# A change to a kernel

A Trainium2 kernel in raw Bass. Each change is traced through the code before it is run; then its result is given, and at the end why.

## The inputs

The reference program's inputs, by name, type and shape:

~~~text
x: float32 [50000, 128]
src: int32 [25000]
dst: int32 [25000]
edge_attr_64: float32 [25000, 64]
L0_gnn_W: float32 [128, 128]
L0_gnn_b: float32 [128]
L1_gnn_w1: float32 [320, 128]
L1_gnn_b1: float32 [128]
L1_gnn_w2: float32 [128, 128]
L1_gnn_b2: float32 [128]
L1_gnn_wg: float32 [320, 128]
L1_gnn_bg: float32 [128]
L1_gnn_wu: float32 [256, 128]
L1_gnn_bu: float32 [128]
~~~

## The kernel

This version passes the check below. Parts that the changes do not touch are left out, as marked.

~~~python
import numpy as np
import concourse.bass as bass
from concourse import mybir
from contextlib import ExitStack
F32, I32, F16, BF16 = mybir.dt.float32, mybir.dt.int32, mybir.dt.float16, mybir.dt.bfloat16
ALU, ACT = mybir.AluOpType, mybir.ActivationFunctionType
def gnn_kernel(nc, x, src, dst, edge_attr, W, b, w1, b1, w2, b2, wg, bg, wu, bu, out):
    P = 128
    N, D = x.shape
    E = src.shape[0]
    DE = edge_attr.shape[1]
    K = P - 2
    GT = 4
    T_REAL = -(-E // K)
    T = -(-T_REAL // (2 * GT)) * 2 * GT
    G = T // GT
    STEPS = G // 2
    R = 5
    RSTEPS = G // R
    assert RSTEPS * R == G
    SLOTS = T * P
    LAST_ROWS = E - (T_REAL - 1) * K
    NODE_GROUP = GT * P
    NG = -(-N // NODE_GROUP)
    NG_LAST_P = (N - (NG - 1) * NODE_GROUP) // GT
    PAIRS = NG // 2
    assert NG % 2 == 0 and 2 * STEPS == PAIRS + 1 and (N - (NG - 1) * NODE_GROUP) % GT == 0
    HI = -(-N // P)
# ... lines 29 to 32 left out
    EPS = 1e-5
# ... lines 34 to 40 left out
    x1_tab = dram("x1_tab", (SLOTS + N, D), F32)
    def slots_of(tab, g):
        return tab[bass.ds(g * (GT * P), GT * P), :].rearrange("(t s) d -> s t d", s=P)
    def nodes_of(tab, g, base=0, parts=P):
        return tab[bass.ds(g * NODE_GROUP + base, parts * GT), :].rearrange("(p j) d -> p (j d)", j=GT)
    ctx = ExitStack()
    with ctx:
        def sb(name, shape, dt=F32):
            return ctx.enter_context(nc.sbuf_tensor(name, shape, dt))
        def sem(name):
            return ctx.enter_context(nc.semaphore(name))
        bank = [ctx.enter_context(nc.psum_tensor(f"bank{i}", [P, 512], F32)) for i in range(8)]
        ident = sb("ident", [P, P])
        before = sb("before", [P, P])
# ... lines 55 to 58 left out
        iota_h = sb("iota_h", [P, HI], F16)
# ... lines 60 to 65 left out
        w2sb, wux, wua = sb("w2sb", [P, D]), sb("wux", [P, D]), sb("wua", [P, D])
# ... lines 67 to 71 left out
        plain_h = sb("plain_h", [P, D])
# ... lines 73 to 77 left out
        rows = sb("rows", [P, 6, 2, P])
# ... lines 79 to 94 left out
        hi_i, hi_f, lo_f = sb("hi_i", [P, T], I32), sb("hi_f", [P, T]), sb("lo_f", [P, T])
        hot_lo, hot_hi = sb("hot_lo", [P, 2, GT, P], F16), sb("hot_hi", [P, 2, GT, HI], F16)
# ... lines 97 to 100 left out
        part = sb("part", [P, 2, T])
# ... lines 102 to 104 left out
        s_consts, s_mask0, s_load, s_idx_ld, s_chain = (sem(n) for n in ("s_consts", "s_mask0", "s_load", "s_idx_ld", "s_chain"))
        s_prefill, s_pe0, s_act0 = (sem(n) for n in ("s_prefill", "s_pe0", "s_act0"))
        s_wt = sem("s_wt")
        s_keys, s_tab = sem("s_keys"), sem("s_tab")
        s_hot, s_hot_used = sem("s_hot"), sem("s_hot_used")
        s_pool_turn = sem("s_pool_turn")
        s_act_turn = sem("s_act_turn")
        mark = {}
        room = sb("room", [P, 38 * GT * D])
        taken = [0, 0]
        def view(area, slots, *shape):
            lo = taken[area]
            taken[area] += slots
            assert taken[area] <= 38
            v_ = room[:, lo * GT * D:(lo + slots) * GT * D]
            if shape[0] == "rows":
                return v_.rearrange("p (u e) -> p u e", u=slots)
            if shape[0] == "tiles":
                return v_.rearrange("p (t d) -> p t d", d=D)
            return v_.rearrange("p (u t d) -> p u t d", u=slots, t=GT)
        xs, axs = view(0, 2, "groups"), view(0, 2, "groups")
        tabs = sb("tabs", [P, 2, GT, 2])
        ids_h, ids_a, ids_c = (sb(f"ids_{n}", [P, 2, GT], I32) for n in "hac")
# ... lines 128 to 142 stand in the diff
        sA_xs, sA_tab = ([sem(f"a_{n}{u}") for u in range(2)] for n in ("xs", "tab"))
        s_carry0, s_carry1, s_cst0, s_cst1, s_cpe0, s_cpe1 = (sem(n) for n in ("s_carry0", "s_carry1", "s_cst0", "s_cst1", "s_cpe0", "s_cpe1"))
        AT = (0, 1, 0, 1, 2)
        bx1, bz, bh = view(1, R, "groups"), view(1, R, "groups"), view(1, R, "groups")
        baT = view(1, 3, "rows")
        bS, bxs, bxd = view(1, R, "groups"), view(1, R, "groups"), view(1, R, "groups")
        bkey = view(1, R, "rows")
        sB = {n: sem("b_" + n) for n in ("ids", "S", "A", "Aev", "O", "h", "z", "x1")}
        sB_xs, sB_key, sB_xd, sB_st = ([sem(f"b_{n}{u}") for u in range(R)] for n in ("xs", "key", "xd", "st"))
        cxs, cxd, cea = sb("cxs", [P, 2, GT, D]), sb("cxd", [P, 2, GT, D]), sb("cea", [P, 2, GT, DE])
        turned = sb("turned", [P, 4, GT * P])
        csT, cdT, ceT = turned[:, 0:2, :], turned[:, 2:4, :], sb("ceT", [DE, 2, GT * P])
        per = 2 * GT * P
# ... lines 156 to 158 left out
        sC = {n: sem("c_" + n) for n in ("ids", "cfl", "T", "sT", "dT", "eT", "H", "h", "G", "g", "M", "m", "part", "partev")}
        sC_xs, sC_xd, sC_ea, sC_st = ([sem(f"c_{n}{u}") for u in range(2)] for n in ("xs", "xd", "ea", "st"))
        dms, dkey, dS, dxd, daT, dh, dz, dout = bxs, bkey, bS, bxd, baT, bh, bz, bx1
        dxT = turned[:, 0:3, :]
        sD = {n: sem("d_" + n) for n in ("ids", "S", "A", "Aev", "T", "Tev", "O", "h", "z", "out")}
        sD_ms, sD_key, sD_xd, sD_st = ([sem(f"d_{n}{u}") for u in range(R)] for n in ("ms", "key", "xd", "st"))
        block = ctx.enter_context(nc.Block())
        def steps(eng, body, count=STEPS):
            body(0)
# ... lines 168 to 175 stand in the diff
        def back3(u):
            return next(d for d in range(1, R + 1) if AT[(u - d) % R] == AT[u])
        class Chain:
            def __init__(self, eng, semaphore, share=0):
# ... lines 180 to 200 stand in the diff
            link = prep.link
            nc.vector.memset(dst_i[:, :, :], int(NO_KEY))
            nc.vector.memset(src_i[:, :, :], 0)
# ... lines 204 to 211 left out
            link(nc.vector.memset(rows[:, :, :, :], 0.0))
# ... lines 213 to 280 left out
            nc.vector.tensor_scalar(idx_out[:, :], cols[:, QB, :], SKIP, None, ALU.add)
            inv_sqrt(prep, rdst[:, :], tmp_c[:, :], half_c[:, :], scr_c[:, :])
            link(nc.vector.tensor_tensor(rdst[:, :], rdst[:, :], valid[:, :], ALU.mult))
# ... lines 284 to 286 left out
            nc.vector.tensor_scalar(bias3[:, :, :], bias_part[:, :, :], third_m[:, 0:1], None, ALU.mult)
            link(nc.vector.tensor_tensor(bias_rest[:, :, :], bias_in[:, :, :], bias_part[:, :, :], ALU.subtract))
            for n in (1, 2):
                link(nc.vector.tensor_copy(bias_part[:, :, :], bias_rest[:, :, :]))
                for w in range(4):
                    nc.vector.scalar_tensor_tensor(bias3[:, w, :], bias_part[:, w, :], third_m[:, n:n + 1], bias3[:, w, :], ALU.mult, ALU.add)
                link(nc.vector.tensor_tensor(bias_rest[:, :, :], bias_rest[:, :, :], bias_part[:, :, :], ALU.subtract))
            v.wait_ge(s_wt, 1)
# ... lines 295 to 310 stand in the diff
                return ins
            def normalize(nm, at, dest, z, n):
                for t in range(n):
# ... lines 314 to 365 stand in the diff
            nc.vector.tensor_scalar(tab[:, 4, :], tab[:, 0, :], 1.0, None, ALU.max)
            link(nc.vector.tensor_scalar(tab[:, 7, :], node_i[:, :], float(SLOTS), None, ALU.add))
            inv_sqrt(prep, tab[:, 5, :], tab[:, 4, :], tab[:, 8, :], tab[:, 6, :])
            v.wait_ge(s_pe0, 5)
            link(nc.vector.tensor_copy(tab[:, 1, :], bank[6][:, 0:HI]))
            link(nc.vector.tensor_tensor_scan(tab[:, 2, :], ones[:, 0:HI], tab[:, 1, :], 0.0, ALU.mult, ALU.add))
            link(nc.vector.tensor_tensor(tab[:, 3, :], tab[:, 2, :], tab[:, 1, :], ALU.subtract))
            link(nc.vector.tensor_tensor(tab[:, 3, :], tab[:, 3, :], bank[5][:, 0:HI], ALU.add))
            link(nc.vector.tensor_scalar(tab_i[:, :], tab[:, 3, :], 0.5 - K / 2, 1.0 / K, ALU.add, ALU.mult))
            link(nc.vector.tensor_copy(tab[:, 6, :], tab_i[:, :]))
            link(nc.vector.scalar_tensor_tensor(tab[:, 3, :], tab[:, 6, :], float(P - K), tab[:, 3, :], ALU.mult, ALU.add))
            link(nc.vector.tensor_tensor(tab[:, 6, :], tab[:, 3, :], tab[:, 7, :], ALU.subtract))
            link(nc.vector.scalar_tensor_tensor(tab[:, 6, :], tab[:, 0, :], 0.0, tab[:, 6, :], ALU.is_gt, ALU.mult))
            link(nc.vector.tensor_tensor(tab[:, 6, :], tab[:, 6, :], tab[:, 7, :], ALU.add))
# ... lines 380 to 383 left out
            for w in range(2):
                nc.vector.tensor_copy(tab_out[:, 0:full, :, w], bank[4 + w][:, 0:full * P].rearrange("p (c l) -> p c l", c=full))
# ... lines 386 to 395 stand in the diff
                    if not first(s):
                        v.wait_ge(sA["part"], g - 1)
                    nc.vector.tensor_copy(idx_x1[:, bass.ds(g * GT, GT)], tabs[:, u, :, 1])
                    chain.link(nc.vector.tensor_tensor(weight0[0:K, bass.ds(g * GT, GT)], tabs[0:K, u, :, 0],
                                                       rdst[0:K, bass.ds(g * GT, GT)], ALU.mult))
                    nc.vector.tensor_tensor(flw[:, u, :, :], firstlast[:, bass.ds(g * GT, GT), :],
# ... lines 402 to 408 stand in the diff
                nc.vector.tensor_tensor(chain_a[:, 0, 1:T], lk, wh[:, 0:T - 1], ALU.mult)
                nc.vector.tensor_tensor(chain_b[:, 0, 1:T], lk, part[:, 1, 0:T - 1], ALU.mult)
                nc.vector.tensor_tensor(chain_a[:, 1, 0:T - 1], lk, wh[:, 1:T], ALU.mult)
                link(nc.vector.tensor_tensor(chain_b[:, 1, 0:T - 1], lk, part[:, 0, 1:T], ALU.mult))
                nc.vector.tensor_tensor_scan(carry[:, 0, 1:T], chain_a[:, 0, 1:T], chain_b[:, 0, 1:T], 0.0, ALU.mult, ALU.add)
                link(nc.vector.tensor_tensor_scan(carry[:, 1, 0:T - 1][:, ::-1], chain_a[:, 1, 0:T - 1][:, ::-1],
                                                  chain_b[:, 1, 0:T - 1][:, ::-1], 0.0, ALU.mult, ALU.add))
                v.sem_inc(s_cpe, 1)
                v.wait_ge(s_cpe, 2)
                nc.vector.tensor_copy(carry_rows[:, :, :, :].rearrange("p a c d -> p (a c d)"), bank[6][:, :]).then_inc(s_carry, 1)
            carries(sA["partev"], s_cpe0, s_carry0)
            def select(S, keys, weights, s, u, s_key, s_used, s_out):
# ... lines 421 to 423 left out
                for t in range(GT):
                    at = g * GT + t
# ... lines 426 to 428 left out
            def edge_layer(keys, S, weights, xd, h, z, dest, sem_of, s_key, s_xd, xd_count, s_st, st_count, s_done):
                def residual(s, u):
# ... lines 431 to 434 left out
                    nc.vector.tensor_tensor(z[:, u, :, :], xd[:, u, :, :], h[:, u, :, :], ALU.add).then_inc(sem_of["z"], 1)
# ... lines 436 to 438 left out
                def step(s, ahead=True):
# ... lines 440 to 448 left out
                    if behind:
                        chain.link(statistics(s - 1, R - 1))
                        sums(norm_e, 0, R * GT)
                        for u in range(R):
                            if not (isinstance(s, int) and s == 1):
                                v.wait_ge(s_st[u], st_count * (s - 1))
                            normalize(norm_e, u * GT, dest[:, u, :, :], z[:, u, :, :], GT).then_inc(s_done, 1)
# ... lines 456 to 461 left out
            chain = Chain(v, sem("s_chain_b"), share=16)
            edge_layer(bkey, bS, weight0, bxd, bh, bz, bx1, sB, sB_key, sB_xd, 64, sB_st, 16, sB["x1"])
            def product_c(g, u, n):
# ... lines 465 to 468 left out
                nc.vector.scalar_tensor_tensor(cm[:, u, :, :].rearrange("p t d -> p (t d)"), cg[:, u, :, :].rearrange("p t d -> p (t d)"),
                                               1.0, bank[5][:, :], ALU.add, ALU.mult).then_inc(sC["m"], 1)
            def step_c(s):
                for u in range(2):
                    g = s * 2 + u
                    if not first(s):
                        v.wait_ge(sC["part"], g - 1)
                    nc.vector.tensor_tensor(cfl[:, u, :, :], firstlast[:, bass.ds(g * GT, GT), :],
                                            weight1[:, bass.ds(g * GT, GT)].unsqueeze(2).to_broadcast([P, GT, 2]),
                                            ALU.mult).then_inc(sC["cfl"], 1)
                    v.wait_ge(sC["T"], g + 1)
                    if not first(s):
                        v.wait_ge(sC["G"], g - 1)
# ... lines 482 to 490 left out
            product_c(G - 1, 1, STEPS - 1)
            carries(sC["partev"], s_cpe1, s_carry1)
            chain = Chain(v, sem("s_chain_d"), share=16)
            edge_layer(dkey, dS, weight1, dxd, dh, dz, dout, sD, sD_key, sD_xd, 16, sD_st, 64, sD["out"])
        @block.scalar
        def _(act):
            def turn():
                act.sem_inc(s_act_turn, 1)
            act.wait_ge(s_load, 16 * 15)
            nc.scalar.activation(plain_h[:, :], bias_in[:, B_B, :], ACT.Tanh).then_inc(s_act0, 1)
            def keep_part(g, u, s_part, s_partev, b0):
                act.wait_ge(s_part, g + 1)
# ... lines 503 to 529 stand in the diff
                nc.scalar.activation(bh[:, u, :, :].rearrange("p t d -> p (t d)"), bank[3 + AT[u]][:, :], ACT.Tanh).then_inc(sB["h"], 1)
            def step_b(s):
                for u in range(R):
                    g = s * R + u
                    act.wait_ge(sB["A"], g + 1)
                    free(act, sB["O"], g, back3(u))
                    nc.scalar.activation(baT[:, AT[u], :], bank[AT[u]][:, :], ACT.Copy).then_inc(sB["Aev"], 1)
                    if not (first(s) and u == 0):
# ... lines 538 to 540 left out
            with act.Fori(2, RSTEPS) as s:
                step_b(s)
            tanh_b(G - 1, R - 1)
            def gates_c(g, u):
# ... lines 545 to 548 left out
                nc.scalar.activation(chT[:, u, :], bank[3][:, :], ACT.Silu, bias=b1c[:, 0:1]).then_inc(sC["h"], 1)
                act.wait_ge(sC["G"], g + 1)
                if not early:
                    act.wait_ge(sC["m"], g - 1)
                nc.scalar.activation(cg[:, u, :, :].rearrange("p t d -> p (t d)"), bank[4][:, :], ACT.Tanh, scale=0.5).then_inc(sC["g"], 1)
            def step_c(s):
                for u in range(2):
                    g = s * 2 + u
                    act.wait_ge(sC["T"], g + 1)
                    if not first(s):
                        act.wait_ge(sC["G"], g - 1)
                    nc.scalar.activation(csT[:, u, :], bank[0][:, :], ACT.Copy).then_inc(sC["sT"], 1)
                    nc.scalar.activation(ceT[:, u, :], bank[2][0:DE, :], ACT.Copy).then_inc(sC["eT"], 1)
# ... lines 562 to 572 left out
            def silu_d(g, u):
                act.wait_ge(sD["O"], g + 1)
                free(act, sD["z"], g, R)
                nc.scalar.activation(dh[:, u, :, :].rearrange("p t d -> p (t d)"), bank[6 + u % 2][:, :], ACT.Silu).then_inc(sD["h"], 1)
            def step_d(s):
                for u in range(R):
# ... lines 579 to 581 left out
                    nc.scalar.activation(dxT[:, AT[u], :], bank[3 + AT[u]][:, :], ACT.Copy).then_inc(sD["Tev"], 1)
                    act.wait_ge(sD["A"], g + 1)
                    nc.scalar.activation(daT[:, AT[u], :], bank[AT[u]][:, :], ACT.Copy).then_inc(sD["Aev"], 1)
# ... lines 585 to 592 left out
        def _(pe):
            mm = nc.tensor.matmul
            def transpose(dest, src_, parts=P):
                return nc.tensor.transpose(dest, src_, ident[0:parts, 0:parts])
# ... lines 597 to 600 left out
            for c in range(2):
                for n, col in enumerate((scan_lo[:, c, K - 1:K], scan_hi[:, c, 0:1], tile_flags[:, c, 0:1], tile_flags[:, c, 1:2])):
                    at = (n % 2) * 2 * P + c * P
# ... lines 604 to 609 left out
            mm(bank[3][:, :], ones[0:1, 0:P], line[0:1, 2:4, :].rearrange("o a b -> o (a b)"), start=True, stop=True).then_inc(s_pe0, 1)
            pe.wait_ge(s_chain, mark["rows"])
            for n in range(6):
                transpose(bank[n][:, 0:P], rows[:, n, 0, :])
                ins = transpose(bank[n][:, P:T], rows[0:T - P, n, 1, :], T - P)
            ins.then_inc(s_pe0, 1)
            mm(bank[7][:, 0:HI], zerosb[:, 0:P], zerosb[:, 0:HI], start=True, stop=False)
            pe.wait_ge(s_chain, mark["weights"])
            def bias_mm(dest, n):
# ... lines 619 to 648 stand in the diff
            mm(bank[6][:, 0:HI], ones[:, 0:P], tab[:, 0, :], start=True, stop=True).then_inc(s_pe0, 1)
            pe.wait_ge(s_chain, mark["tab"])
            for c in range(HC):
                n = min(P, HI - c * P)
                for w, q in enumerate((5, 6)):
# ... lines 654 to 662 stand in the diff
                    pe.wait_ge(sA["flw"], g + 1)
                    if not first(s):
                        pe.wait_ge(sA["partev"], g - 1)
# ... lines 666 to 672 stand in the diff
                    for c in range(2):
                        ins = transpose(bank[6][:, (2 * a + c) * P:(2 * a + c + 1) * P], carry[:, a, c * P:(c + 1) * P])
                ins.then_inc(s_cpe, 1)
            carry_mm(s_cpe0)
            def out_b(g, u):
# ... lines 678 to 681 left out
                for t in range(GT):
                    ins = mm(o[:, tile_at(t)], baT[:, AT[u], tile_at(t)], WT[:, :], start=False, stop=t == GT - 1)
                ins.then_inc(sB["O"], 1)
# ... lines 685 to 700 left out
            pe.wait_ge(sB["h"], G)
# ... lines 702 to 718 left out
            def messages_c(g, u):
# ... lines 720 to 726 left out
                mm(bank[3][:, :], w1e[:, :], ceT[:, u, :], start=False, stop=True).then_inc(sC["H"], 1)
# ... lines 728 to 734 left out
                ins.then_inc(sC["G"], 1)
# ... lines 736 to 742 left out
            def part_c(g, u):
                pe.wait_ge(sC["m"], g + 1)
                pe.wait_ge(sC["cfl"], g + 1)
                if not (isinstance(g, int) and g < 2):
                    pe.wait_ge(sC["partev"], g - 1)
                for t in range(GT):
                    ins = mm(bank[6 + u][:, 2 * t:2 * t + 2], cm[:, u, t, :], cfl[:, u, t, :], start=t == 0, stop=t == GT - 1)
                ins.then_inc(sC["part"], 1)
# ... lines 751 to 766 left out
            pe.wait_ge(sC["partev"], G)
            carry_mm(s_cpe1)
            def out_d(g, u):
                pe.wait_ge(sD["Tev"], g + 1)
# ... lines 771 to 777 left out
                ins.then_inc(sD["O"], 1)
# ... lines 779 to 800 left out
        def _(sp):
# ... lines 802 to 808 left out
            with nc.allow_non_contiguous_dma(reason="one key per tile"):
                pairs = ((prev_i[1:P, 0:1], K - 1, P - 1), (prev_i[0:C1_TILES, 1:2], P * K - 1, C1_TILES),
                         (next_i[:, 0:1], K, P), (next_i[0:C1_TILES - 1, 1:2], (P + 1) * K, C1_TILES - 1))
                for tile, at, n in pairs:
                    sp.dma_start(tile, dst[at:at + (n - 1) * K + 1].unsqueeze(1)[::K, :]).then_inc(s_idx_ld, 16)
            for tile, ap in ((Wsb[:, :], W), (w1s[:, :], w1[0:D, :]), (w1d[:, :], w1[D:2 * D, :]), (w1e[:, :], w1[2 * D:, :]),
                             (wgs[:, :], wg[0:D, :]), (wgd[:, :], wg[D:2 * D, :]), (wge[:, :], wg[2 * D:, :]),
                             (w2sb[:, :], w2), (wux[:, :], wu[0:D, :]), (wua[:, :], wu[D:, :]),
                             (b1c[:, :], b1.unsqueeze(1))):
                sp.dma_start(tile, ap).then_inc(s_load, 16)
            for n, ap in ((B_B, b), (B_B2, b2), (B_BG, bg), (B_BU, bu)):
                sp.dma_start(bias_in[:, n, :], ap.unsqueeze(0).to_broadcast([P, D])).then_inc(s_load, 16)
# ... lines 821 to 855 stand in the diff
                         tab_out[:, 0:full, :, :].rearrange("p c l w -> p c (l w)")).then_inc(s_tab, 16)
            sp.dma_start(node_tab[full * P * P:HI * P, :].rearrange("(p l) w -> p (l w)", l=P),
                         tab_out[0:HI - full * P, full, :, :].rearrange("p l w -> p (l w)")).then_inc(s_tab, 16)
            for u in range(2):
                sp.wait_ge(sH_st[u], 16 * STEPS)
            def load_a(s, u):
# ... lines 862 to 881 stand in the diff
                    sp.dma_start(src_feat.rearrange("(t s) d -> t s d", s=P)[c * P:c * P + n, K + side, :],
                                 carry_rows[0:n, side, c, :]).then_inc(s_cst0, 16)
            sp.wait_ge(s_cst0, 64)
            sp.wait_ge(s_keys, 32)
            def load_b(s, u):
                g = s * R + u
                free(sp, sB["S"], g, R)
                sp.dma_start(bkey[:, u, :], key_rows[bass.ds(g * GT, GT), :].rearrange("t s -> (t s)").unsqueeze(0)
                             .to_broadcast([P, GT * P])).then_inc(sB_key[u], 16)
                free(sp, sB["A"], g, R)
                sp.dma_start(bxs[:, u, :, :], slots_of(src_feat, g)).then_inc(sB_xs[u], 16)
            def store_b(s, u):
                g = s * R + u
                sp.wait_ge(sB["x1"], g + 1)
                sp.dma_start(slots_of(x1_tab, g), bx1[:, u, :, :]).then_inc(sB_st[u], 16)
# ... lines 897 to 910 left out
            def load_c(s, u):
# ... lines 912 to 914 left out
                sp.dma_start(cxd[:, u, :, :], slots_of(x1_tab, g)).then_inc(sC_xd[u], 16)
                at = g * (GT * K)
                if isinstance(g, int) and g == G - 1:
                    full = T_REAL - 1 - g * GT
                    sp.dma_start(cea[0:K, u, 0:full, :],
                                 edge_attr[at:at + full * K, :].rearrange("(t i) d -> i t d", i=K)).then_inc(sC_ea[u], 16)
                    sp.dma_start(cea[0:LAST_ROWS, u, full, :], edge_attr[at + full * K:E, :]).then_inc(sC_ea[u], 16)
                else:
                    sp.dma_start(cea[0:K, u, :, :],
                                 edge_attr[bass.ds(at, GT * K), :].rearrange("(t i) d -> i t d", i=K)).then_inc(sC_ea[u], 16)
# ... lines 925 to 941 left out
            for u in range(2):
                sp.wait_ge(sC_st[u], 16 * STEPS)
# ... lines 944 to 949 left out
            def load_d(s, u):
                g = s * R + u
                free(sp, sD["S"], g, R)
                sp.dma_start(dkey[:, u, :], key_rows[bass.ds(g * GT, GT), :].rearrange("t s -> (t s)").unsqueeze(0)
                             .to_broadcast([P, GT * P])).then_inc(sD_key[u], 16)
                free(sp, sD["A"], g, R)
                sp.dma_start(dms[:, u, :, :], slots_of(messages, g)).then_inc(sD_ms[u], 16)
            def load_residual_d(s, u):
                g = s * R + u
                free(sp, sD["z"], g, R)
                sp.dma_start(dxd[:, u, :, :], slots_of(x1_tab, g)).then_inc(sD_xd[u], 16)
# ... lines 961 to 974 left out
        def _(pool):
# ... lines 976 to 984 left out
            nc.gpsimd.affine_select(out=before[:, :], in_=ones[:, 0:P], pattern=[[1, P]], compare_op=ALU.is_gt,
                                    fill=0.0, base=0, channel_multiplier=-1).then_inc(s_consts, 1)
            def turn():
                pool.sem_inc(s_pool_turn, 1)
            def take_ids(ids, idx, s, u, s_ids, n=2):
                g = s * n + u
                nc.gpsimd.tensor_copy(ids[:, u, :], idx[:, bass.ds(g * GT, GT)]).then_inc(s_ids, 1)
                pool.wait_ge(s_ids, g + 1)
                turn()
            def gather(dest, table, ids, u, t, s_done):
                nc.gpsimd.indirect_dma_start(dest, None, table, bass.IndirectOffsetOnAxis(ap=ids[:, u, t:t + 1], axis=0)
                                             ).then_inc(s_done, 16)
            pool.wait_ge(s_chain, mark["deg"])
            def step_h(s):
                for u in range(2):
                    if not first(s):
                        pool.wait_ge(sH_st[u], 16 * s)
                        turn()
                    take_ids(ids_h, idx_src, s, u, s_hids)
                    for t in range(GT):
                        gather(xs[:, u, t, :], x[:, :], ids_h, u, t, sH_xs[u])
            steps(pool, step_h)
            pool.wait_ge(s_tab, 32)
            def step_a(s):
                for u in range(2):
                    if not first(s):
                        pool.wait_ge(sA["flw"], s * 2 + u - 1)
                        turn()
                    take_ids(ids_a, idx_src, s, u, sA["ids"])
                    for t in range(GT):
                        gather(tabs[:, u, t, :], node_tab[:, :], ids_a, u, t, sA_tab[u])
            steps(pool, step_a)
            def step_b(s):
                for u in range(R):
                    if not first(s):
                        pool.wait_ge(sB["z"], s * R + u - R + 1)
                        turn()
                    take_ids(ids_b, idx_dst, s, u, sB["ids"], R)
                    for t in range(GT):
                        gather(bxd[:, u, t, :], x[:, :], ids_b, u, t, sB_xd[u])
# ... lines 1025 to 1031 stand in the diff
                        pool.wait_ge(sC["T"], s * 2 + u - 1)
                        turn()
                    take_ids(ids_c, idx_x1, s, u, sC["ids"])
# ... lines 1035 to 1041 stand in the diff
                        pool.wait_ge(sD_st[u], 64 * s)
                        turn()
                    take_ids(ids_d, idx_out, s, u, sD["ids"], R)
                    pool.wait_ge(sD["out"], s * R + u + 1)
                    turn()
                    for t in range(GT):
                        nc.gpsimd.indirect_dma_start(out[:, :], bass.IndirectOffsetOnAxis(ap=ids_d[:, u, t:t + 1], axis=0),
                                                     dout[:, u, t, :], None, bounds_check=N - 1, oob_is_err=False
                                                     ).then_inc(sD_st[u], 16)
            steps(pool, step_d, RSTEPS)
# ... lines 1052 to 1067 left out
~~~

## The check

Each version is built for the chip and then run in the instruction-level simulator with its race detector on. The run must end, and the outputs must be finite and agree with the reference within bounds. A version can fail by a data race, a semaphore race, a deadlock, NaN or inf, wrong values, a read of memory that it has not written, or a refusal by the build. The simulator fills memory that was never written with NaN and refuses most reads of bytes that still belong to an earlier tile. The race detector takes semaphore waits and drains, with what follows from them, as order. Queue order serves between TensorE's matmuls and transposes, except in the row-tile case below; on another engine it does not order a compute instruction's write after an earlier compute instruction's read, whatever the distance. It also counts as data races, when nothing orders them, two engines on one PSUM bank and 32-partition quadrant, reads included; two matmuls from different row tiles of one tiling mode into one bank and quadrant; and two Pool instructions in which different Q7 cores both read or both write the same 16 partitions, the cores being counted from each operand's start partition. A wait on an engine's compute instruction covers its earlier compute instructions. Most reads of SBUF or PSUM bytes last written under another tensor's name are refused, padding included.

## Change 1, to the kernel above

~~~diff
--- before.py
+++ after.py
@@ -128,15 +128,17 @@
         ids_b, ids_d = (sb(f"ids_{n}", [P, R, GT], I32) for n in "bd")
         flw = sb("flw", [P, 2, GT, 2])
         PT = 2 * GT
-        nx, nz, nx1, nh, nout = (view(0, 2, "tiles") for _ in range(5))
-        nx1T = view(0, 2, "rows")
+        nx, nz, nx1, nh, nz2, nout = ([view(0, 2, "tiles") for _ in range(2)] for _ in range(6))
+        nx1T = [view(0, 2, "rows") for _ in range(2)]
         class Norm:
             def __init__(self, name, n):
                 self.st = sb(name + "_st", [P, n, 6])
                 self.tmp = sb(name + "_tmp", [P, 4, n])
                 self.mean, self.var, self.mhalf, self.rstd = (sb(name + t, [P, n]) for t in ("_mean", "_var", "_mhalf", "_rstd"))
+        shift_n = sb("shift_n", [P, 2 * PT])
         norm_n, norm_e = Norm("norm_n", 2 * PT), Norm("norm_e", R * GT)
-        sN = {n: sem("n_" + n) for n in ("nx", "z1", "x1", "T", "Tev", "O", "h", "z2", "out", "x1st", "outst")}
+        sN = {n: sem("n_" + n) for n in ("z1", "norm", "x1", "T", "Tev", "O", "h", "z2", "out")}
+        sN_x, sN_x1st, sN_outst = ([sem(f"n_{n}_{q}") for q in range(2)] for n in ("x", "x1st", "outst"))
         sH_xs, sH_st = ([sem(f"h_{n}{u}") for u in range(2)] for n in ("xs", "st"))
         s_hids = sem("h_ids")
         sA = {n: sem("a_" + n) for n in ("ids", "flw", "part", "partev")}
@@ -168,8 +170,28 @@
             with eng.Fori(1, count - 1) as s:
                 body(s)
             body(count - 1)
+        assert STEPS % 2 == 1 and PAIRS == 2 * STEPS - 1
+        HALF = STEPS // 2
+        def steps_h(eng, body):
+            body(0, 0, 0)
+            body(1, 0, 1)
+            body(2, 1, 0)
+            with eng.Fori(1, HALF) as i:
+                body(i * 2 + 1, i, 1)
+                body(i * 2 + 2, i + 1, 0)
+        def steps_a(eng, body):
+            body(0, HALF, 1)
+            body(1, HALF + 1, 0)
+            body(2, HALF + 1, 1)
+            with eng.Fori(1, HALF - 1) as i:
+                body(i * 2 + 1, i + HALF + 1, 0)
+                body(i * 2 + 2, i + HALF + 1, 1)
+            body(STEPS - 2, 2 * HALF, 0)
+            body(STEPS - 1, 2 * HALF, 1)
         def first(s):
             return isinstance(s, int) and s == 0
+        def before_pair(k, n):
+            return isinstance(k, int) and k < n
         def free(eng, semaphore, g, back):
             if not (isinstance(g, int) and g < back):
                 eng.wait_ge(semaphore, g - back + 1)
@@ -180,21 +202,23 @@
                 self.eng, self.semaphore, self.share, self.base, self.used = eng, semaphore, share, 0, 0
             def begin(self, s):
                 self.base, self.used = s * self.share, 0
-            def link(self, ins):
+            def link(self, ins, beside=None, n=0):
                 self.used += 1
                 ins.then_inc(self.semaphore, 1)
+                if beside is not None:
+                    beside(n)
                 self.eng.wait_ge(self.semaphore, self.base + self.used)
             def end(self):
                 assert self.used <= self.share, self.used
                 if self.used < self.share:
                     self.eng.sem_inc(self.semaphore, self.share - self.used)
-        def inv_sqrt(chain, y, v_, mhalf, tmp):
+        def inv_sqrt(chain, y, v_, mhalf, tmp, beside=None, n=0):
             nc.vector.tensor_scalar(mhalf, v_, -0.5, None, ALU.mult)
-            chain.link(nc.vector.tensor_scalar(y.bitcast(I32), v_.bitcast(I32), -0.5, float(0x5F3759DF), ALU.mult, ALU.add))
-            for _ in range(3):
-                chain.link(nc.vector.tensor_tensor(tmp, y, y, ALU.mult))
-                chain.link(nc.vector.tensor_tensor(tmp, tmp, mhalf, ALU.mult))
-                chain.link(nc.vector.scalar_tensor_tensor(y, tmp, 1.5, y, ALU.add, ALU.mult))
+            chain.link(nc.vector.tensor_scalar(y.bitcast(I32), v_.bitcast(I32), -0.5, float(0x5F3759DF), ALU.mult, ALU.add), beside, n)
+            for i in range(3):
+                chain.link(nc.vector.tensor_tensor(tmp, y, y, ALU.mult), beside, n + 3 * i + 1)
+                chain.link(nc.vector.tensor_tensor(tmp, tmp, mhalf, ALU.mult), beside, n + 3 * i + 2)
+                chain.link(nc.vector.scalar_tensor_tensor(y, tmp, 1.5, y, ALU.add, ALU.mult), beside, n + 3 * i + 3)
         @block.vector
         def _(v):
             prep = Chain(v, s_chain)
@@ -295,16 +319,16 @@
             link(nc.vector.tensor_copy(WT[:, :], bank[6][:, 0:P]))
             mark["weights"] = prep.used
             v.wait_ge(s_act0, 1)
-            def sums(nm, lo, hi):
+            def sums(nm, lo, hi, beside=lambda i: None):
                 tmp, st = nm.tmp, nm.st
                 nc.vector.tensor_tensor(tmp[:, 0, lo:hi], st[:, lo:hi, 1], st[:, lo:hi, 4], ALU.add)
                 nc.vector.tensor_tensor(tmp[:, 1, lo:hi], st[:, lo:hi, 1], st[:, lo:hi, 4], ALU.subtract)
-                chain.link(nc.vector.tensor_tensor(tmp[:, 2, lo:hi], st[:, lo:hi, 2], st[:, lo:hi, 5], ALU.add))
+                chain.link(nc.vector.tensor_tensor(tmp[:, 2, lo:hi], st[:, lo:hi, 2], st[:, lo:hi, 5], ALU.add), beside, 0)
                 nc.vector.tensor_scalar(nm.mean[:, lo:hi], tmp[:, 0, lo:hi], 0.5, None, ALU.mult)
-                chain.link(nc.vector.scalar_tensor_tensor(tmp[:, 3, lo:hi], tmp[:, 1, lo:hi], D / 4.0, tmp[:, 1, lo:hi], ALU.mult, ALU.mult))
-                chain.link(nc.vector.tensor_tensor(tmp[:, 3, lo:hi], tmp[:, 3, lo:hi], tmp[:, 2, lo:hi], ALU.add))
-                chain.link(nc.vector.tensor_scalar(nm.var[:, lo:hi], tmp[:, 3, lo:hi], 1.0 / D, EPS, ALU.mult, ALU.add))
-                inv_sqrt(chain, nm.rstd[:, lo:hi], nm.var[:, lo:hi], nm.mhalf[:, lo:hi], tmp[:, 0, lo:hi])
+                chain.link(nc.vector.scalar_tensor_tensor(tmp[:, 3, lo:hi], tmp[:, 1, lo:hi], D / 4.0, tmp[:, 1, lo:hi], ALU.mult, ALU.mult), beside, 1)
+                chain.link(nc.vector.tensor_tensor(tmp[:, 3, lo:hi], tmp[:, 3, lo:hi], tmp[:, 2, lo:hi], ALU.add), beside, 2)
+                chain.link(nc.vector.tensor_scalar(nm.var[:, lo:hi], tmp[:, 3, lo:hi], 1.0 / D, EPS, ALU.mult, ALU.add), beside, 3)
+                inv_sqrt(chain, nm.rstd[:, lo:hi], nm.var[:, lo:hi], nm.mhalf[:, lo:hi], tmp[:, 0, lo:hi], beside, 4)
             def stats(nm, at, z, n):
                 for t in range(n):
                     ins = nc.vector.bn_stats(nm.st[:, at + t, :], z[:, t, :])
@@ -314,52 +338,53 @@
                     ins = nc.vector.tensor_scalar(dest[:, t, :], z[:, t, :], nm.mean[:, at + t:at + t + 1],
                                                   nm.rstd[:, at + t:at + t + 1], ALU.subtract, ALU.mult)
                 return ins
-            def nodes(k, k_first=False, k_last=False):
-                here, there = not k_last, not k_first
+            def nodes(j, q, here=True, beside=lambda i: None):
+                k = j * 2 + q
+                there = not before_pair(k, 2)
                 if here:
-                    v.wait_ge(sN["nx"], 32 * (k + 1))
+                    v.wait_ge(sN_x[q], 32 * (j + 1))
                     if there:
-                        v.wait_ge(sN["x1"], k)
-                    chain.link(nc.vector.tensor_tensor(nz[:, :, :], nx[:, :, :],
-                                                       plain_h[:, :].unsqueeze(1).to_broadcast([P, PT, D]), ALU.add))
-                    v.sem_inc(sN["z1"], 1)
-                    last = stats(norm_n, 0, nz, PT)
+                        v.wait_ge(sN["x1"], k - 1)
+                    nc.vector.tensor_tensor(nz[q], nx[q], plain_h[:, :].unsqueeze(1).to_broadcast([P, PT, D]),
+                                            ALU.add).then_inc(sN["z1"], 1)
                 if there:
-                    v.wait_ge(sN["h"], 2 * k)
-                    if not (isinstance(k, int) and k == 1):
-                        v.wait_ge(sN["out"], k - 1)
-                    chain.link(nc.vector.tensor_tensor(nh[:, :, :], nx1[:, :, :], nh[:, :, :], ALU.add))
-                    last = stats(norm_n, PT, nh, PT)
+                    v.wait_ge(sN["h"], 2 * (k - 1))
+                    if not before_pair(k, 4):
+                        v.wait_ge(sN["out"], k - 3)
+                    nc.vector.tensor_tensor(nz2[q], nx1[q], nh[q], ALU.add).then_inc(sN["z2"], 1)
+                if here:
+                    v.wait_ge(sN["z1"], k + 1)
+                    last = stats(norm_n, 0, nz[q], PT)
+                if there:
+                    v.wait_ge(sN["z2"], k - 1)
+                    last = stats(norm_n, PT, nz2[q], PT)
                 chain.link(last)
-                sums(norm_n, 0 if here else PT, 2 * PT if there else PT)
-                if here:
-                    if there:
-                        v.wait_ge(sN["x1st"], 32 * k)
-                    normalize(norm_n, 0, nx1, nz, PT).then_inc(sN["x1"], 1)
-                if there:
-                    if not (isinstance(k, int) and k == 1):
-                        v.wait_ge(sN["outst"], 32 * (k - 1))
-                    normalize(norm_n, PT, nout, nh, PT).then_inc(sN["out"], 1)
-            def hot(s, u):
+                lo, hi = 0 if here else PT, 2 * PT if there else PT
+                if not before_pair(k, 1):
+                    v.wait_ge(sN["x1"], k if here else PAIRS)
+                if not before_pair(k, 3):
+                    v.wait_ge(sN["out"], k - 2)
+                sums(norm_n, lo, hi, beside)
+                nc.vector.scalar_tensor_tensor(shift_n[:, lo:hi], norm_n.mean[:, lo:hi], -1.0, norm_n.rstd[:, lo:hi],
+                                               ALU.mult, ALU.mult).then_inc(sN["norm"], 1)
+            def hot(s, u, t):
                 g = s * 2 + u
-                if not first(s):
+                if t == 0 and not first(s):
                     v.wait_ge(s_hot_used, g - 1)
-                for t in range(GT):
-                    at = g * GT + t
-                    nc.vector.tensor_scalar(hot_lo[:, u, t, :], iota_h[:, 0:P], lo_f[:, bass.ds(at, 1)], None, ALU.is_equal)
-                    ins = nc.vector.tensor_scalar(hot_hi[:, u, t, :], iota_h[:, :], hi_f[:, bass.ds(at, 1)], None, ALU.is_equal)
-                ins.then_inc(s_hot, 1)
-            chain = Chain(v, sem("s_chain_h"), share=18)
-            def step_h(s):
+                at = g * GT + t
+                nc.vector.tensor_scalar(hot_lo[:, u, t, :], iota_h[:, 0:P], lo_f[:, bass.ds(at, 1)], None, ALU.is_equal)
+                ins = nc.vector.tensor_scalar(hot_hi[:, u, t, :], iota_h[:, :], hi_f[:, bass.ds(at, 1)], None, ALU.is_equal)
+                if t == GT - 1:
+                    ins.then_inc(s_hot, 1)
+            chain = Chain(v, sem("s_chain_h"), share=16)
+            def step_h(s, j, q):
+                def beside(i):
+                    if 1 <= i <= 2 * GT:
+                        hot(s, (i - 1) // GT, (i - 1) % GT)
                 chain.begin(s)
-                hot(s, 0)
-                hot(s, 1)
-                nodes(s, first(s))
+                nodes(j, q, True, beside)
                 chain.end()
-            step_h(0)
-            step_h(1)
-            with v.Fori(2, STEPS) as s:
-                step_h(s)
+            steps_h(v, step_h)
             v.wait_ge(s_pe0, 4)
             link(nc.vector.tensor_copy(tab[:, 0, :], bank[7][:, 0:HI]))
             mark["counts"] = prep.used
@@ -386,10 +411,10 @@
                 ins = nc.vector.tensor_copy(tab_out[0:rest, full, :, w], bank[4 + w][0:rest, full * P:HC * P])
             link(ins)
             mark["tabout"] = prep.used
-            chain = Chain(v, sem("s_chain_a"), share=20)
-            def step_a(s):
+            chain = Chain(v, sem("s_chain_a"), share=18)
+            def step_a(s, j, q):
                 chain.begin(s)
-                nodes(s + STEPS, False, isinstance(s, int) and s == STEPS - 1)
+                nodes(j, q, not (isinstance(s, int) and s == STEPS - 1))
                 for u in range(2):
                     g = s * 2 + u
                     v.wait_ge(sA_tab[u], 64 * (s + 1))
@@ -402,7 +427,9 @@
                                             weight0[:, bass.ds(g * GT, GT)].unsqueeze(2).to_broadcast([P, GT, 2]),
                                             ALU.mult).then_inc(sA["flw"], 1)
                 chain.end()
-            steps(v, step_a)
+            steps_a(v, step_a)
+            chain.begin(STEPS)
+            nodes(STEPS, 0, False)
             def carries(s_partev, s_cpe, s_carry):
                 v.wait_ge(s_partev, G)
                 lk, wh = linked[:, 1:T], whole
@@ -503,27 +530,47 @@
                 turn()
                 nc.scalar.activation(part[:, :, bass.ds(g * GT, GT)].rearrange("p a t -> p t a"),
                                      bank[b0 + u][:, 0:2 * GT].rearrange("p (t a) -> p t a", a=2), ACT.Copy).then_inc(s_partev, 1)
-            def nodes(k, k_first=False):
-                for w in range(2):
-                    act.wait_ge(sN["T"], 2 * k + w + 1)
-                    if not k_first:
-                        act.wait_ge(sN["O"], 2 * k + w - 1)
-                    nc.scalar.activation(nx1T[:, w, :], bank[w][:, :], ACT.Copy).then_inc(sN["Tev"], 1)
-                for w in range(2):
-                    if w == 0 and not k_first:
-                        act.wait_ge(sN["out"], k)
-                    act.wait_ge(sN["O"], 2 * k + w + 1)
-                    nc.scalar.activation(nh[:, w * GT:(w + 1) * GT, :].rearrange("p t d -> p (t d)"), bank[2 + w][:, :],
-                                         ACT.Silu).then_inc(sN["h"], 1)
-            nodes(0, True)
-            with act.Fori(1, STEPS) as k:
-                nodes(k)
-            def step_a(s):
-                if not (isinstance(s, int) and s == STEPS - 1):
-                    nodes(s + STEPS)
+            def nodes(j, q, here=True):
+                k = j * 2 + q
+                act.wait_ge(sN["norm"], k + 1)
+                if here:
+                    if not before_pair(k, 2):
+                        act.wait_ge(sN_x1st[q], 32 * j)
+                    turn()
+                    for t in range(PT):
+                        ins = nc.scalar.activation(nx1[q][:, t, :], nz[q][:, t, :], ACT.Identity, bias=shift_n[:, t:t + 1],
+                                                   scale=norm_n.rstd[:, t:t + 1])
+                    ins.then_inc(sN["x1"], 1)
+                if not before_pair(k, 2):
+                    if not before_pair(k, 4):
+                        act.wait_ge(sN_outst[q], 32 * (j - 1))
+                    turn()
+                    for t in range(PT):
+                        ins = nc.scalar.activation(nout[q][:, t, :], nz2[q][:, t, :], ACT.Identity,
+                                                   bias=shift_n[:, PT + t:PT + t + 1], scale=norm_n.rstd[:, PT + t:PT + t + 1])
+                    ins.then_inc(sN["out"], 1)
+                if here:
+                    for w in range(2):
+                        act.wait_ge(sN["T"], 2 * k + w + 1)
+                        if not before_pair(k, 2):
+                            act.wait_ge(sN["O"], 2 * k + w - 3)
+                        nc.scalar.activation(nx1T[q][:, w, :], bank[w][:, :], ACT.Copy).then_inc(sN["Tev"], 1)
+                    if not before_pair(k, 2):
+                        act.wait_ge(sN["z2"], k - 1)
+                    for w in range(2):
+                        act.wait_ge(sN["O"], 2 * k + w + 1)
+                        nc.scalar.activation(nh[q][:, w * GT:(w + 1) * GT, :].rearrange("p t d -> p (t d)"), bank[2 + w][:, :],
+                                             ACT.Silu).then_inc(sN["h"], 1)
+            steps_h(act, lambda s, j, q: nodes(j, q))
+            def step_a(s, j, q):
                 for u in range(2):
-                    keep_part(s * 2 + u, u, sA["part"], sA["partev"], 4)
-            steps(act, step_a)
+                    if not first(s):
+                        keep_part(s * 2 - 2 + u, u, sA["part"], sA["partev"], 4)
+                nodes(j, q, not (isinstance(s, int) and s == STEPS - 1))
+            steps_a(act, step_a)
+            for u in range(2):
+                keep_part(G - 2 + u, u, sA["part"], sA["partev"], 4)
+            nodes(STEPS, 0, False)
             def tanh_b(g, u):
                 act.wait_ge(sB["O"], g + 1)
                 free(act, sB["z"], g, R)
@@ -619,30 +666,31 @@
                 return mm(dest, onesb[:, :], bias3[:, n, :].unsqueeze(1).to_broadcast([P, GT, D]), start=True, stop=False)
             def tile_at(t):
                 return slice(t * P, (t + 1) * P)
-            def nodes(k, k_first=False):
+            def nodes(j, q):
+                k = j * 2 + q
                 pe.wait_ge(sN["x1"], k + 1)
                 for w in range(2):
-                    if not k_first:
+                    if not before_pair(k, 1):
                         pe.wait_ge(sN["Tev"], 2 * k + w - 1)
                     for t in range(GT):
-                        ins = transpose(bank[w][:, tile_at(t)], nx1[:, w * GT + t, :])
+                        ins = transpose(bank[w][:, tile_at(t)], nx1[q][:, w * GT + t, :])
                     ins.then_inc(sN["T"], 1)
                 for w in range(2):
                     pe.wait_ge(sN["Tev"], 2 * k + w + 1)
-                    if not k_first:
+                    if not before_pair(k, 1):
                         pe.wait_ge(sN["h"], 2 * k + w - 1)
                     bias_mm(bank[2 + w][:, :], B_BU)
                     for t in range(GT):
-                        ins = mm(bank[2 + w][:, tile_at(t)], nx1T[:, w, tile_at(t)], wux[:, :], start=False, stop=t == GT - 1)
+                        ins = mm(bank[2 + w][:, tile_at(t)], nx1T[q][:, w, tile_at(t)], wux[:, :], start=False, stop=t == GT - 1)
                     ins.then_inc(sN["O"], 1)
-            def step_h(s):
+            def step_h(s, j, q):
+                nodes(j, q)
                 for u in range(2):
                     pe.wait_ge(s_hot, s * 2 + u + 1)
                     for t in range(GT):
                         ins = mm(bank[7][:, 0:HI], hot_lo[0:K, u, t, :], hot_hi[0:K, u, t, :], start=False, stop=False)
                     ins.then_inc(s_hot_used, 1)
-                nodes(s, first(s))
-            steps(pe, step_h)
+            steps_h(pe, step_h)
             mm(bank[7][:, 0:HI], zerosb[:, 0:P], zerosb[:, 0:HI], start=False, stop=True).then_inc(s_pe0, 1)
             pe.wait_ge(s_chain, mark["counts"])
             mm(bank[5][:, 0:HI], before[:, :], tab[:, 0, :], start=True, stop=True)
@@ -654,9 +702,9 @@
                     ins = transpose(bank[4 + w][0:n, c * P:(c + 1) * P], tab[:, q, c * P:c * P + n])
             ins.then_inc(s_pe0, 1)
             pe.wait_ge(s_chain, mark["tabout"])
-            def step_a(s):
+            def step_a(s, j, q):
                 if not (isinstance(s, int) and s == STEPS - 1):
-                    nodes(s + STEPS)
+                    nodes(j, q)
                 for u in range(2):
                     g = s * 2 + u
                     pe.wait_ge(sA_xs[u], 16 * (s + 1))
@@ -666,7 +714,7 @@
                     for t in range(GT):
                         ins = mm(bank[4 + u][:, 2 * t:2 * t + 2], axs[:, u, t, :], flw[:, u, t, :], start=t == 0, stop=t == GT - 1)
                     ins.then_inc(sA["part"], 1)
-            steps(pe, step_a)
+            steps_a(pe, step_a)
             def carry_mm(s_cpe):
                 pe.wait_ge(s_cpe, 1)
                 for a in range(2):
@@ -821,35 +869,37 @@
             sp.wait_ge(s_chain, mark["keys"])
             sp.dma_start(key_rows[0:P, :], rows[:, QK, 0, :]).then_inc(s_keys, 16)
             sp.dma_start(key_rows[P:T, :], rows[0:T - P, QK, 1, :]).then_inc(s_keys, 16)
-            def load_nodes(k):
+            def load_nodes(j, q):
                 for w in range(2):
-                    g = k * 2 + w
+                    g = (j * 2 + q) * 2 + w
                     parts = NG_LAST_P if isinstance(g, int) and g == NG - 1 else P
-                    sp.dma_start(nx[0:parts, w * GT:(w + 1) * GT, :].rearrange("p j d -> p (j d)"),
-                                 nodes_of(x, g, 0, parts)).then_inc(sN["nx"], 16)
-            def store_nodes(k, tile, table, base, s_done):
+                    sp.dma_start(nx[q][0:parts, w * GT:(w + 1) * GT, :].rearrange("p j d -> p (j d)"),
+                                 nodes_of(x, g, 0, parts)).then_inc(sN_x[q], 16)
+            def store_nodes(j, q, tile, table, base, s_done):
                 for w in range(2):
-                    g = k * 2 + w
+                    g = (j * 2 + q) * 2 + w
                     parts = NG_LAST_P if isinstance(g, int) and g == NG - 1 else P
                     sp.dma_start(nodes_of(table, g, base, parts),
                                  tile[0:parts, w * GT:(w + 1) * GT, :].rearrange("p j d -> p (j d)")).then_inc(s_done, 16)
-            def nodes(k, k_first=False, k_last=False, k_next=True):
-                if k_next:
+            def nodes(j, q, here=True, ahead=True):
+                k = j * 2 + q
+                if ahead:
                     sp.wait_ge(sN["z1"], k + 1)
-                    load_nodes(k + 1)
-                if not k_last:
+                    load_nodes(j + 1, q)
+                if here:
                     sp.wait_ge(sN["x1"], k + 1)
-                    store_nodes(k, nx1, x1_tab, SLOTS, sN["x1st"])
-                if not k_first:
-                    sp.wait_ge(sN["out"], k)
-                    store_nodes(k - 1, nout, out, 0, sN["outst"])
-            load_nodes(0)
-            def step_h(s):
+                    store_nodes(j, q, nx1[q], x1_tab, SLOTS, sN_x1st[q])
+                if not before_pair(k, 2):
+                    sp.wait_ge(sN["out"], k - 1)
+                    store_nodes(j - 1, q, nout[q], out, 0, sN_outst[q])
+            load_nodes(0, 0)
+            load_nodes(0, 1)
+            def step_h(s, j, q):
                 for u in range(2):
                     sp.wait_ge(sH_xs[u], 64 * (s + 1))
                     sp.dma_start(slots_of(src_feat, s * 2 + u), xs[:, u, :, :]).then_inc(sH_st[u], 16)
-                nodes(s, first(s))
-            steps(sp, step_h)
+                nodes(j, q)
+            steps_h(sp, step_h)
             sp.wait_ge(s_chain, mark["tabout"])
             full = HC - 1
             sp.dma_start(node_tab[0:full * P * P, :].rearrange("(c p l) w -> p c (l w)", p=P, l=P),
@@ -862,20 +912,24 @@
                 if not first(s):
                     sp.wait_ge(sA["part"], s * 2 + u - 1)
                 sp.dma_start(axs[:, u, :, :], slots_of(src_feat, s * 2 + u)).then_inc(sA_xs[u], 16)
-            def step_a(s):
-                k = s + STEPS
+            def step_a(s, j, q):
                 end = isinstance(s, int)
-                nodes(k, False, end and k == PAIRS, not (end and k >= PAIRS - 1))
                 if not (end and s == STEPS - 1):
                     for u in range(2):
                         load_a(s + 1, u)
+                nodes(j, q, not (end and s == STEPS - 1), not (end and s >= STEPS - 3))
             for u in range(2):
                 load_a(0, u)
-            step_a(0)
-            with sp.Fori(1, STEPS - 3) as s:
-                step_a(s)
-            for s in range(STEPS - 3, STEPS):
-                step_a(s)
+            body = step_a
+            body(0, HALF, 1)
+            body(1, HALF + 1, 0)
+            body(2, HALF + 1, 1)
+            with sp.Fori(1, HALF - 2) as i:
+                body(i * 2 + 1, i + HALF + 1, 0)
+                body(i * 2 + 2, i + HALF + 1, 1)
+            for s in range(STEPS - 4, STEPS):
+                body(s, (s + STEPS) // 2, (s + STEPS) % 2)
+            nodes(STEPS, 0, False, False)
             sp.wait_ge(s_carry0, 1)
             for side in range(2):
                 for c, n in ((0, P), (1, T - P)):
@@ -1025,7 +1079,8 @@
             steps(pool, step_b, RSTEPS)
             for u in range(R):
                 pool.wait_ge(sB_st[u], 16 * RSTEPS)
-            pool.wait_ge(sN["x1st"], 32 * PAIRS)
+            for q in range(2):
+                pool.wait_ge(sN_x1st[q], 32 * (STEPS - q))
             def step_c(s):
                 for u in range(2):
                     if not first(s):
@@ -1035,7 +1090,8 @@
                     for t in range(GT):
                         gather(cxs[:, u, t, :], x1_tab[:, :], ids_c, u, t, sC_xs[u])
             steps(pool, step_c)
-            pool.wait_ge(sN["outst"], 32 * PAIRS)
+            for q in range(2):
+                pool.wait_ge(sN_outst[q], 32 * (STEPS - q))
             def step_d(s):
                 for u in range(R):
                     if not first(s):
~~~

### Trace

1. Hunks in order.
- 128: nx, nz, nx1, nh, nz2, nout become pairs, as does nx1T, all in `room` area 0. It adds `shift_n`, sN["norm"], sN_x, sN_x1st and sN_outst per parity.
- 168: adds steps_h, steps_a and before_pair.
- 180: `link` and `inv_sqrt` take `beside`.
- 295, 314: `sums` takes `beside`. Vector `nodes` computes z1, z2, statistics and shift. `hot` is split per t. Chain share is 16.
- 386, 402: share is 18, with an extra nodes(STEPS, 0, False).
- 503: ACT now normalizes into nx1 and nout with Identity. keep_part runs one step late.
- 619, 654, 666: PE runs nodes before the hot matmuls, with nx1 and nx1T per parity.
- 821, 862: SP loads two pairs ahead and stores per parity.
- 1025, 1035: Pool waits on the per-parity store semaphores.

2. Space of area 0, in slots: xs 0-2, axs 2-4, nx 4-8, nz 8-12, nx1 12-16, nh 16-20, nz2 20-24, nout 24-28, nx1T 28-32. The total of 32 satisfies `assert taken[area] <= 38`. Previously the area ended at 16: 4, plus five tiles of 2, plus nx1T 2. shift_n adds 16 floats, 64 bytes a partition, which is small.

3. Area 1 uses the same `room` bytes: bx1 0-5, bz 5-10, bh 10-15, baT 15-18, bS 18-23, bxs 23-28, bxd 28-33, bkey 33-38. The sum is exactly 38. Before the change bS, bxs, bxd and bkey lay beyond slot 16 and shared nothing with area 0. Now bxd covers all of nx1T, bxs covers nz2's last slot and all of nout, and bS covers nh's last two slots and part of nz2.

4. Chain counts. `nodes` links once for `last`, 4 times in `sums` and 10 times in `inv_sqrt`, giving 15. That fits share 16. Step_a shows one further link per u, giving 17 of 18. The `beside` indices run 0 to 13, and hot uses 1 to 8, which are (0,0) to (1,3): all eight tiles, once each.

5. Could the new order deadlock?
- Step_h at s: vector's hot needs s_hot_used 2s+u-1, which PE gives in step s-1. PE's nodes(k) needs x1 k+1, from ACT after norm k+1, and vector raises norm after hot. No cycle there.
- SP's load for pair k is issued in its nodes(k-2), after z1 k-1. Vector's nodes(k) needs h 2(k-1), i.e. pairs 0 to k-2, and ACT completes these before its nodes(k-1) ends.
- Phase A: ACT's keep_part for step s-1 needs PE's part of step s-1, which PE issues before its step s. PE's part at step s needs partev g-1, given by ACT before its nodes of step s. That order advances too.

6. Could ACT read shift_n or rstd while vector rewrites them? Before `sums`, vector waits for sN["x1"] at k and sN["out"] at k-2, which cover ACT's reads for the previous pair. At the final call it waits for x1 at PAIRS. ACT waits for norm k+1, whose instruction comes after all linked writes. The first out is raised in nodes(2), so at k=3 out 1 is reachable. Identity with [P,1] SBUF bias and scale is within what the Trainium skill gives for an ACTIVATE.

7. nx1[q] is overwritten by ACT at k. Its readers are vector's z2 (before norm k+1), PE's transposes of pair k-2 (T was waited on by ACT) and the store (sN_x1st[q] 32*j, i.e. j earlier stores of two DMAs each). The parity semaphores count one buffer each, so the values are full counts.

8. Who holds nx1T when Pool starts on bxd? Pool's printed code runs `steps(pool, step_a)` and then `def step_b` with nothing left out between, up to `gather(bxd[:, u, t, :], x[:, :], ids_b, ...)`. At s=0 the only guard is `if not first(s)`, so no wait on sB["z"] occurs. `take_ids` waits only on Pool's own tensor_copy. Thus all five bxd buffers, slots 28-32, are written after whatever Pool's step_a waited for.

9. Pool's last such wait is step_a at s=STEPS-1, u=1: `pool.wait_ge(sA["flw"], s * 2 + u - 1)`, value 2(STEPS-1). The flw increments to that value come from vector steps through STEPS-2. In step STEPS-2 vector has issued nodes for k = 2*STEPS-2 = PAIRS-1, with q=0. That call waits for h 2(k-1), covering pairs through PAIRS-3, and for x1 at PAIRS-1, covering normalization of pair PAIRS-2 but not its transpose.

10. Pair PAIRS-1 then goes on: norm PAIRS, ACT writes nx1[0], PE transposes it, and ACT executes `nc.scalar.activation(nx1T[q][:, w, :], bank[w][:, :], ACT.Copy)` with q=0, slots 28 and 29. PE reads them in `mm(..., nx1T[q][:, w, tile_at(t)], wux...)`. All of this follows norm PAIRS, and nothing in Pool's path waits for Tev, O or h of that pair. bxd u=0 is slot 28 and u=1 is slot 29: the same bytes.

11. Might another edge close it? Vector's flw in step STEPS-2 waits for sA_tab and for part of the previous step. That step's part stands in PE after nodes(PAIRS-2), so PE's reads of nx1T[1] are covered as far as the printed wait `sA["part"], g - 1` reaches. Nothing comparable covers pair PAIRS-1: PE's part of step STEPS-2 comes after nodes(PAIRS-1), and vector waits for it only in step STEPS-1, where Pool no longer waits on flw. The gather DMA and ACT's write are therefore unordered, on every schedule.

12. A second place: SP's load_b writes bxs, slots 23-27, while `store_nodes(j - 1, q, nout[q], ...)` reads nout[0] in 24-25 and nout[1] in 26-27. Printed waits before load_b's definition are s_cst0 and s_keys, neither raised by those stores. The Trainium skill says two DMAs from one engine are not ordered without the completion semaphore. Lines 897-910, which call load_b, are left out, so this one stays secondary.

13. Weighing. Counts, chain shares and the wait cycle come out sound. The enlarged area 0 now reaches bxd, whose first gathers never had to wait for the node phase. If the overlap lands, pair PAIRS-1 could also get wrong numbers, but the detector would report the unordered accesses first. The forecast is a data race on `room` slots 28-29, between Pool's gather into bxd and ACT's write or PE's read of nx1T[0].

Verdict before the run: it fails with a data race (chance of passing: 4 in 100).

### Result

The version failed with a data race.

~~~text
RaceCondition: Single-core race (core 0)
WRITE(room) without proper synchronization with prior op READ(room) which is PE instruction #1296, but this WRITE is only synchronized with PE instructions through #1286. The current op is SDMA packets on SWDGE queue 0 (qPoolDynamic) engines 0,1,2,3,4,5,6,7,8,9,10,11,12,13,14,15 (#400 on engine 0).
Prior Instruction I-4380 :  PE Matmult out=[dt.float32@bank2_set:[[512, 128], [1, 128]]] in=[dt.float32@wux_set:[[128, 128], [1, 128]], dt.float32@room_set+14336:[[19456, 128], [1, 128]]] start_tensor_calc=False stop_tensor_calc=False tile_size=(128, 128) tile_position=(0, 0) 
Current Instruction I-6804 :  PL DMACopy out=[dt.float32@room_set+14336:[[19456, 128], [1, 128]]] in=[dt.float32@in_x_dram_set:[[128, 50000], [1, 128]], dt.int32@ids_b_set:[[20, 128], [1, 1]], R[Pool_last_index_6802]] queue=qPoolDynamic mode=Copy oob_is_err=True cce_op=AluOpType.bypass single_packet=False ant_dge_precooked=False  update:S[b_xd0]+=16
~~~

## Trying a fix

Steps 8 to 11 found this. Offset 14336 over 512 floats is slot 28. I-4380 is the pair matmul reading nx1T[0]; I-6804 is the first bxd gather. Pool must await the last sN["O"]. Step 12's bxs load gets the missing store waits too.

~~~diff
--- before.py
+++ after.py
@@ -938,4 +938,6 @@
             sp.wait_ge(s_cst0, 64)
             sp.wait_ge(s_keys, 32)
+            for q in range(2):
+                sp.wait_ge(sN_outst[q], 32 * (STEPS - q))
             def load_b(s, u):
                 g = s * R + u
@@ -1069,4 +1071,5 @@
                         gather(tabs[:, u, t, :], node_tab[:, :], ids_a, u, t, sA_tab[u])
             steps(pool, step_a)
+            pool.wait_ge(sN["O"], 2 * PAIRS)
             def step_b(s):
                 for u in range(R):
~~~

PE raises sN["O"] twice a pair, so 2 * PAIRS covers every read of nx1T and, through Tev, ACT's writes. No pair waits for phase B, so no cycle arises. The parity counts match STEPS and STEPS - 1 stores of two DMAs each. The remaining risk is another overlap in room, such as bh over nx1 or bS over nz2; the likely key-load wait in `select` orders those after SP's wait for the last out. Chance of passing: 80 in 100.

The patched version passed the check.

The run confirms that the race on slot 28 is gone; the patched version was not run on a chip. Pool's wait cures it, at the cost of starting the first `bxd` gathers only after the last pair's matmuls. The cause calls SP's store waits "missing", but the carry stores behind `s_cst0` were issued later on SP's queue and likely already gave that order. What the try says of the key-load wait in `select` rests on lines that are left out (421 to 423).

## Why change 1 failed

Storage that one phase leaves to another needs an order that covers the old phase's last reads and writes. A wait under a guard such as `if not first(s)` orders only later trips of the new phase. Before the change, disjoint slots protected `bxd`: area 0 ended at 16 and `bxd` began at 28.

A chip is exposed too (not run): the Trainium skill's architecture page calls unsynced access to one memory a real hazard.

The trace in hindsight. The forecast was right. Step 9 decided it, with 10 and 11.
Two slips. Step 1: "nx, nz, nx1, nh, nz2, nout become pairs"; nz2 is new, since five tiles stood before. Step 12: "Printed waits before load_b's definition are s_cst0 and s_keys"; `sp.wait_ge(s_carry0, 1)` is printed there too, though the nout stores do not raise it either.
Step 12's second fault is not confirmed: the patched version waits for the nout stores before `load_b`. The printed `sp.wait_ge(s_cst0, 64)` likely orders it already. Those carry DMAs are issued from SP after the nout stores, and step 12 passed over that within one ring a later packet's write comes after an earlier packet's read. The left-out lines that call load_b may add order as well.

To carry over. When a change enlarges one area of a shared buffer, recompute the slots of both areas and, for each newly overlapping pair, trace the new phase's first-trip write back to an order that covers the old phase's last reads and writes; a guarded wait skipped on the first trip gives none.
